# A change to a kernel

A Trainium2 kernel in raw Bass. Each change is traced through the code before it is run; then its result is given, and at the end why.

## The inputs

From the reference program:

~~~python
kernel_name = 'mk_decoder_preln_d2_seqx_r4_22b0cf'
~~~

The reference program's inputs, by name, type and shape:

~~~text
x: float32 [4, 1024, 256]
ctx_1024: float32 [4, 154, 256]
L0_attn_qkv_w: float32 [256, 768]
L0_attn_qkv_b: float32 [768]
L0_attn_w1_write: float32 [256, 64]
L0_attn_w2_write: float32 [256, 64]
L0_attn_w1_read: float32 [256, 64]
L0_attn_w2_read: float32 [256, 64]
L0_attn_kv_geo_w: float32 [256, 512]
L0_attn_out_w: float32 [256, 256]
L0_attn_out_b: float32 [256]
L0_attn_kv_gate: float32 []
L0_attn_mem_scale: float32 [16]
L0_attn_decay_logits: float32 [16]
L0_xattn_Wq: float32 [256, 256]
L0_xattn_bq: float32 [256]
L0_xattn_Wk: float32 [256, 256]
L0_xattn_bk: float32 [256]
L0_xattn_Wv: float32 [256, 256]
L0_xattn_bv: float32 [256]
L0_xattn_Wo: float32 [256, 256]
L0_xattn_bo: float32 [256]
L0_ffn_w1: float32 [1024, 256]
L0_ffn_conv_w: float32 [1024, 1, 3]
L0_ffn_conv_b: float32 [1024]
L0_ffn_w2: float32 [256, 1024]
L1_attn_w_in: float32 [768, 256]
L1_attn_b_in: float32 [768]
L1_attn_w_out: float32 [256, 256]
L1_attn_b_out: float32 [256]
L1_xattn_Wq: float32 [256, 256]
L1_xattn_bq: float32 [256]
L1_xattn_Wk: float32 [256, 256]
L1_xattn_bk: float32 [256]
L1_xattn_Wv: float32 [256, 256]
L1_xattn_bv: float32 [256]
L1_ffn_router_w: float32 [16, 256]
L1_ffn_router_bias: float32 [16]
L1_ffn_up_proj: float32 [16, 256, 128]
L1_ffn_gate_proj: float32 [16, 256, 128]
L1_ffn_down_proj: float32 [16, 128, 256]
L1_ffn_sh_gate: float32 [256, 256]
L1_ffn_sh_up: float32 [256, 256]
L1_ffn_sh_down: float32 [256, 256]
~~~

## The kernel

This version passes the check below. Parts that the changes do not touch are left out, as marked.

~~~python
import math
from contextlib import ExitStack, contextmanager
from itertools import zip_longest
import numpy as np
import concourse.bass as bass
import concourse.mybir as mybir
F32 = mybir.dt.float32
BF16 = mybir.dt.bfloat16
U32 = mybir.dt.uint32
ALU = mybir.AluOpType
ACT = mybir.ActivationFunctionType
AX = mybir.AxisListType
P = 128
B, T, D, S = 4, 1024, 256, 154
NT = T // P
KD = D // P
H, DH = 16, 16
HG = 4
NG = H // HG
GW = HG * DH
HP = P // HG
HALF = 512
PARTS = 6
NR = PARTS * DH
EARLY = 4
NM = 3
HID = 1024
NH = HID // P
NE, ED = 16, 128
PAIRS = 21
CR = 7 * H
CTX = (128, S - 128)
FULL = (128,) * NT
ROUND = 12582912.0
LN_EPS = 1e-5
NEG = -1e30
J_SIGN = (1.0, -1.0, 1.0, 1.0, -1.0, 1.0)
class Token:
    def __init__(self, sem, count, loops):
        self.sem, self.count, self.loops = sem, count, loops
class Counts:
    def __init__(self, nc, per_trip):
        self.nc, self.per_trip = nc, per_trip
        self.count, self.loops, self.made, self.waited = {}, (), 0, {}
    def add(self, sem, n):
        self.count[sem] = self.count.get(sem, 0) + n
        return Token(sem, self.count[sem], self.loops)
# ... lines 48 to 50 left out
        before = dict(self.count)
# ... lines 52 to 62 left out
    def wait(self, engine, who, token):
        assert self.loops[:len(token.loops)] == token.loops, "a token of a loop that has ended"
        key = (who, token.sem.name)
        if key in self.waited and self.waited[key] >= (len(token.loops), token.count):
            return
        self.waited[key] = (len(token.loops), token.count)
# ... lines 69 to 78 left out
        def restart():
            self.nc.all_engine_barrier()
            for e, sems in engines:
                for s in sems:
                    e.sem_clear(s)
            self.nc.all_engine_barrier()
            self.count, self.waited = {}, {}
            for e, sems in engines[:-1]:
                e.sem_inc(sems[0], 1)
                self.add(sems[0], 1)
# ... lines 89 to 92 left out
class Engine:
    def __init__(self, counts, engine, sem):
        self.counts, self.engine, self.sem = counts, engine, sem
        engine.sem_inc(sem, 1)
        counts.add(sem, 1)
    def after(self, *tokens):
        for t in tokens:
            if t is not None:
                self.counts.wait(self.engine, self.sem.name, t)
    def done(self, instruction):
        instruction.then_inc(self.sem, 1)
        return self.counts.add(self.sem, 1)
    def now(self):
        return self.counts.add(self.sem, 0)
    def back(self, n):
        t = self.now()
        return Token(t.sem, t.count - n, t.loops)
    def own(self, instruction):
        t = self.done(instruction)
        self.after(t)
        return t
class Ring:
    def __init__(self, n, width=1, first=0):
        self.n, self.width, self.first, self.at, self.free = n, width, first, 0, [None] * n
    def take(self, engine):
        slot = self.at % self.n
        self.at += 1
        if self.free[slot] is not None:
            engine.after(self.free[slot])
        self.free[slot] = None
        return slot
    def release(self, slot, token):
        self.free[slot] = token
    def place(self, slot):
        return self.first + slot * self.width
class Area:
    def __init__(self, whole, words):
        self.whole, self.words, self.at = whole, words, 0
    def reset(self):
        self.at = 0
    def take(self, *shape, dtype=F32):
        n = math.prod(shape)
        words = n if dtype == F32 else n // 2
        assert self.at + words <= self.words, (self.at + words, self.words)
        v = self.whole[:, self.at:self.at + words]
        self.at += words
        if dtype != F32:
            v = v.bitcast(dtype)
        if len(shape) == 1:
            return v
        names = "abcde"[:len(shape)]
        sizes = dict(zip(names[1:], shape[1:]))
        return v.rearrange(f"p ({' '.join(names)}) -> p {' '.join(names)}", **sizes)
def spread(ap, axis, n):
    v = ap.unsqueeze(axis)
    shape = list(v.shape)
    shape[axis] = n
    return v.broadcast_to(shape)
def widen(ap, n):
    shape = list(ap.shape)
    shape[-1] = n
    return ap.broadcast_to(shape)
def build_program(nc, io, per_trip):
    c = Counts(nc, per_trip)
    ctx = ExitStack()
    with ctx:
        sem = lambda name: ctx.enter_context(nc.semaphore(name))
        sb = lambda name, *shape, dtype=F32: ctx.enter_context(nc.sbuf_tensor(name, [P, *shape], dtype))
        pe = Engine(c, nc.tensor, sem("pe_done"))
        act = Engine(c, nc.scalar, sem("act_done"))
# ... lines 163 to 168 left out
        ready = Engine(c, nc.vector, sem("group_ready"))
        sp = nc.sync
        owned = [(e.engine, (e.sem,)) for e in (pe, act, dve, pool, ready)] + \
            [(sp, (sem_x, sem_row, *sem_expert, sem_comb, sem_out))]
        def load(dst, src, s):
            sp.dma_start(dst, src).then_inc(s, 16)
            return c.add(s, 16)
        def sp_after(*tokens):
            for t in tokens:
                c.wait(sp, "sp", t)
        psum = ctx.enter_context(nc.psum_tensor("psum", [P, 8, HALF], F32))
        bank = lambda k: psum[:, k, :]
        banks = lambda k, n: psum[:, k:k + n, :]
        resident = {}
# ... lines 183 to 185 left out
        ident = resident["ident"]
# ... lines 187 to 195 left out
        xn = sb("xn", NT, D)
        xT = sb("xT", KD, 1 + T)
        ctxT = sb("ctxT", KD, S)
        gate = sb("gate", NT, H)
        small = sb("small", 512)
        words = (nc.sbuf_bytes_remaining - 256) // 4
        area = Area(sb("work", words), words)
        def phase():
            nc.all_engine_barrier()
            area.reset()
# ... lines 206 to 216 left out
        for k, (w, wq) in enumerate(((w1f, w1q), (w2f, w2q))):
# ... lines 218 to 226 left out
            dve.own(nc.vector.tensor_scalar(mean, bank(k)[:, 0:1], 1.0 / (D * HID), 1e-5,
                                            ALU.mult, ALU.max))
            dve.own(nc.vector.reciprocal(small[:, 2 + k:3 + k], mean))
            dve.own(nc.vector.tensor_scalar(flat, flat, small[:, 2 + k:3 + k], ROUND, ALU.mult, ALU.add))
            dve.own(nc.vector.tensor_scalar(flat, flat, ROUND, -1.0, ALU.subtract, ALU.max))
            dve.own(nc.vector.tensor_scalar(out, flat, 1.0, None, ALU.min))
        act.after(last)
        a = act.done(nc.scalar.activation(decay[0:CR, :], resident["logit_rows"][0:CR, :], ACT.Sigmoid))
        a = act.done(nc.scalar.activation(small[:, 16:32], resident["logits"][:, :], ACT.Sigmoid))
        dve.after(a)
        dve.own(nc.vector.tensor_tensor(mem_decay[:, :], small[:, 16:32], resident["mem_scale"][:, :], ALU.mult))
        def square_root(v, n, eps, at):
            s0, s1, s2 = (small[:, at + j * n:at + (j + 1) * n] for j in range(3))
            t = dve.own(nc.vector.tensor_scalar(s2, v, eps, None, ALU.add))
            act.after(t)
            t = act.done(nc.scalar.activation(s0, s2, ACT.Sqrt))
            dve.after(t)
            dve.own(nc.vector.tensor_scalar(s0, s0, 1e-18, None, ALU.max))
            dve.own(nc.vector.reciprocal(s1, s0))
            dve.own(nc.vector.tensor_tensor(s1, s1, s2, ALU.mult))
            dve.own(nc.vector.tensor_tensor(s0, s0, s1, ALU.add))
            dve.own(nc.vector.tensor_scalar(s0, s0, 0.5, None, ALU.mult))
            return s0
        def layer_norm():
            stats, mv = small[:, 128:128 + 6 * NT], small[:, 192:192 + 2 * NT]
            for i in range(NT):
                t = dve.done(nc.vector.bn_stats(stats[:, 6 * i:6 * i + 6], x[:, i, :]))
            dve.after(t)
            for i in range(NT):
                t = dve.done(nc.vector.bn_aggr(mv[:, 2 * i:2 * i + 2], stats[:, 6 * i:6 * i + 6]))
            dve.after(t)
            mv2 = mv.rearrange("p (i two) -> p two i", two=2)
            root = square_root(mv2[:, 1, :], NT, LN_EPS, 256)
            rstd = small[:, 320:320 + NT]
            dve.own(nc.vector.reciprocal(rstd, root))
            return [dve.done(nc.vector.tensor_scalar(xn[:, i, :], x[:, i, :], mv[:, 2 * i:2 * i + 1],
                                                     rstd[:, i:i + 1], ALU.subtract, ALU.mult))
                    for i in range(NT)]
        def turn_xn(ready):
            for j in range(NT // 2):
                pe.after(ready[2 * j + 1])
                for a in range(2):
                    for k in range(KD):
                        ins = nc.tensor.transpose(bank(j)[:, (2 * a + k) * P:(2 * a + k + 1) * P],
                                                  xn[:, 2 * j + a, k * P:(k + 1) * P], ident[:, :])
                turned = pe.done(ins)
                act.after(turned)
                dst = xT[:, :, 1 + 2 * P * j:1 + 2 * P * (j + 1)].rearrange("p k (a c) -> p a k c", a=2)
                for a in range(2):
                    act.done(nc.scalar.copy(dst[:, a], bank(j)[:, 2 * a * P:2 * (a + 1) * P]
                                            .rearrange("p (k c) -> p k c", k=KD)))
        def norm_phase():
            turn_xn(layer_norm())
            phase()
        def x_tile(i, k):
            return xT[:, k, 1 + P * i:1 + P * (i + 1)]
        def ctx_tile(i, k):
            return ctxT[:, k, P * i:P * i + CTX[i]]
        def project(out, tile, rows, w, ready=None):
            for k in range(KD):
                ins = nc.tensor.matmul(out, tile(k), w[:, k, :], start=(k == 0), stop=(k == KD - 1))
            return pe.done(ins)
        def add_bias(dst, src, bias, token, ring, slot):
            dve.after(token)
            t = dve.done(nc.vector.tensor_tensor(dst, src, bias, ALU.add))
            ring.release(slot, t)
            return t
        def attention(q_all, k_all, v_all, keys, causal, oT):
            ns = len(keys)
            nk = sum(keys)
            first_rows, rows = NR, NR + NM
            parts = [area.take(NT * HG, PARTS, DH, dtype=BF16) for _ in range(2)]
            ahead = [area.take(HG, T, dtype=BF16) for _ in range(2)]
            qT, kT = (area.take(HG, T, dtype=BF16) for _ in range(2))
            V = area.take(ns, HG, HP)
            probs = area.take(4, 2, HALF)
            low = area.take(HALF)
            kept, low_turned = xT[:, 0, 1:1 + T].rearrange("p (half t) -> p half t", half=2), xT[:, 1, 1:1 + HALF]
            idle = xn[:, :, :].rearrange("p i d -> p (i d)").rearrange("p (four i d) -> p four i d", four=4, i=NT)
            tops = small[:, 0:2 * HG * NT].rearrange("p (h i two) -> p h i two", h=HG, two=2)
            top, top_rest = small[:, 64:96], small[:, 96:128]
            top_bf = small[:, 128:128 + 48].bitcast(BF16).rearrange("p (a b) -> p a b", b=NM)
            pool.own(nc.gpsimd.memset(kT[NR:rows, :, :], 1.0))
            pool.own(nc.gpsimd.memset(V, 1.0))
            dve.own(nc.vector.memset(small[:, 0:2 * HG * NT], -3e38))
            def split(e, g, by=None):
                eng, ops = (dve, nc.vector) if (by or (dve, pool)[e]) is dve else (pool, nc.gpsimd)
                src, n = ((q_all, NT), (k_all, ns))[e]
                flat, r = (idle[:, 2 * e + j, 0:n, :].rearrange("p i (h d) -> p (i h) d", d=DH) for j in range(2))
                part = parts[e][:, 0:n * HG]
                high, mid, last = ((0, 1, 2), (3, 4), 5) if e == 0 else ((0, 3, 5), (1, 4), 2)
                turned = pe.now()
                def step(op, *args):
                    def run():
                        eng.after(eng.now(), turned)
                        eng.done(op(*args))
                    return run
                at = lambda j: part[:, :, j, :]
                copy, minus = ops.tensor_copy, ops.tensor_tensor
                return [step(copy, idle[:, 2 * e, 0:n, :], src[:, :, bass.ds(g * GW, GW)]),
                        step(copy, at(high[0]), flat),
                        step(minus, r, flat, at(high[0]), ALU.subtract),
                        step(copy, at(mid[0]), r),
                        step(minus, at(last), r, at(mid[0]), ALU.subtract),
                        step(copy, at(high[1]), at(high[0])),
                        step(copy, at(high[2]), at(high[0])),
                        step(copy, at(mid[1]), at(mid[0]))]
            def first_pass(following, cut_keys=None, cut_queries=None):
                ring = Ring(3, first=4)
                turned, last = {}, {}
                cut, copied = (cut_queries or dve.now(), cut_keys or pool.now()), ready.now()
                def turn(e, h):
                    sizes = FULL if e == 0 else keys
                    pe.after(cut[e])
                    slot = ring.take(pe)
                    dst = bank(ring.place(slot)).bitcast(BF16)
                    for i, size in enumerate(sizes):
                        src = parts[e][0:size, i * HG + h].rearrange("p a b -> p (a b)")
                        ins = nc.tensor.transpose(dst[0:NR, i * P:i * P + size], src, ident_bf[0:size, 0:size])
                    act.after(pe.done(ins), copied)
                    turned[h] = act.done(nc.scalar.copy(ahead[e][0:NR, h, 0:sum(sizes)], dst[0:NR, 0:sum(sizes)]))
                    ring.release(slot, turned[h])
# ... lines 349 to 378 left out
                def turn_top(h):
                    pe.after(last[h])
                    slot = ring.take(pe)
                    dst = bank(ring.place(slot)).bitcast(BF16)
                    for i in range(NT):
                        ins = nc.tensor.transpose(dst[NR:rows, i * P:(i + 1) * P], top_bf[:, h * NT + i, :], ident_bf[:, :])
                    act.after(pe.done(ins))
                    to = qT if h == HG - 1 else ahead[0]
                    ring.release(slot, act.done(nc.scalar.copy(to[NR:rows, h, :], dst[NR:rows, 0:T])))
                def split_keys():
                    for run in split(1, following):
                        run()
# ... lines 391 to 413 left out
            def finish(tail, scored):
                def bring(e, heads, r):
                    dve.after(scored, filled)
                    ready.done(nc.vector.tensor_copy((qT, kT)[e][0:r, heads, :], ahead[e][0:r, heads, :]))
                filled = act.now()
                act.after(scored)
                brings = [(1, slice(0, 2), NR), (1, slice(2, 4), NR), (0, slice(0, 2), rows), (0, slice(2, 3), rows),
                          (0, slice(3, 4), NR)]
                for (piece, *args), b in zip_longest(tail, brings):
                    piece(*args)
                    if b:
                        bring(*b)
# ... lines 426 to 486 left out
                        def run(stage, t=t, stages=stages):
                            op, *args = stages[stage]
                            dve.after(t, dve.now())
                            dve.done(op(*args))
# ... lines 491 to 496 left out
                def some_side():
                    run[0] = min(run[0] + 1, places)
                    upto = min(len(side), -(-len(side) * run[0] // places))
                    for piece, *args in side[min(run[1], upto):upto]:
                        piece(*args)
                    run[1] = max(run[1], upto)
                    if pending:
                        piece, arg = pending.pop(0)
                        piece(arg)
# ... lines 506 to 526 left out
            for e in (1, 0):
                for run in split(e, 0, by=dve):
                    run()
            side, tail = first_pass(1, dve.now())
            for piece, *args in side:
                piece(*args)
            finish(tail, pe.now())
            pe.after(pool.now())
            with c.loop(NG - 1) as g:
                group(g, True)
            group(NG - 1, False)
            phase()
        def out_project(oT, w, bias):
            ring = Ring(8)
            for i in range(NT):
                slot = ring.take(pe)
                for g in range(NG):
                    ins = nc.tensor.matmul(bank(slot)[:, 0:D], oT[:, g, P * i:P * (i + 1)], w[:, g, :],
                                           start=(g == 0), stop=(g == NG - 1))
                dve.after(pe.done(ins))
                dve.own(nc.vector.tensor_tensor(x[:, i, :], x[:, i, :], bank(slot)[:, 0:D], ALU.add))
                t = dve.done(nc.vector.tensor_tensor(x[:, i, :], x[:, i, :], bias[:, :], ALU.add))
                ring.release(slot, t)
            phase()
        def gated_projections(qkv):
            lines = xn[:, :, :]
            fresh = area.take(NT, 2 * D)
            proj, evacuated = Ring(4), {}
            def project_tile(i):
                for w0, w1, weights, dst in ((0, D, resident["qkv"], qkv), (D, 3 * D, resident["qkv"], qkv),
                                             (0, 2 * D, resident["kv_geo"], fresh)):
                    slot = proj.take(pe)
                    t = project(bank(slot)[:, 0:w1 - w0], lambda k: x_tile(i, k), P, weights[:, :, w0:w1])
                    act.after(t)
                    evacuated[i] = act.done(nc.scalar.copy(dst[:, i, w0:w1], bank(slot)[:, 0:w1 - w0]))
                    proj.release(slot, evacuated[i])
                pool.after(evacuated[i])
                pool.done(nc.gpsimd.tensor_tensor(qkv[:, i, :], qkv[:, i, :], resident["qkv_b"][:, :], ALU.add))
            for i in range(NT):
                at = bank(4 + i // 2)[:, 256 * (i % 2):256 * (i % 2 + 1)]
                for k in range(KD):
                    nc.tensor.matmul(at[:, 0:64], xT[:, k, P * i:P * (i + 1)], resident["geo"][:, k, 0:64],
                                     start=(k == 0), stop=(k == KD - 1))
                for k in range(KD):
                    ins = nc.tensor.matmul(at[:, 64:256], x_tile(i, k), resident["geo"][:, k, 64:256],
                                           start=(k == 0), stop=(k == KD - 1))
                if i % 2:
                    act.after(pe.done(ins))
                    copied = act.done(nc.scalar.copy(lines[:, i - 1:i + 1, :].rearrange("p a c -> p (a c)"), bank(4 + i // 2)))
            dve.after(copied)
            for i in range(0, 2):
                project_tile(i)
            pts = lines.rearrange("p i (w r) -> p (i w) r", w=2).rearrange("p n (two c h) -> p n two c h", two=2, c=4)
            one, two = pts[:, :, 0], pts[:, :, 1]
            LN_pair = area.take(2, 2 * NT, 6 * H)
            L, N = (LN_pair[:, a].rearrange("p n (k h) -> p n k h", k=6) for a in range(2))
            LN = area.take(2 * NT, 6, H)
            for i, (k0, n) in enumerate(((0, 3), (3, 2), (5, 1))):
                dve.done(nc.vector.tensor_tensor(L[:, :, k0:k0 + n, :], spread(one[:, :, i, :], 2, n),
                                                 two[:, :, i + 1:4, :], ALU.mult))
                t = dve.done(nc.vector.tensor_tensor(N[:, :, k0:k0 + n, :], one[:, :, i + 1:4, :],
                                                     spread(two[:, :, i, :], 2, n), ALU.mult))
# ... lines 589 to 665 left out
            nc.all_engine_barrier()
        def column_to_rows(columns, dst):
            diag = area.take(NT, P)
            for i in range(NT):
                t = dve.done(nc.vector.tensor_scalar(diag[:, i, :], ident[:, :], columns[:, i:i + 1], None, ALU.mult))
            pe.after(t)
            for i in range(NT):
                ins = nc.tensor.matmul(banks(6, 2).rearrange("p a b -> p (a b)")[:, P * i:P * (i + 1)], ones[:, :],
                                       diag[:, i, :], start=True, stop=True)
            t = pe.done(ins)
            act.after(t)
            return act.done(nc.scalar.copy(dst, banks(6, 2).rearrange("p a b -> p (a b)")))
        def quantiser(top, inverse, scale, w_inverse):
            dve.own(nc.vector.tensor_scalar(top, top, 1e-5, None, ALU.max))
            dve.own(nc.vector.reciprocal(scale, top))
            dve.own(nc.vector.tensor_scalar(scale, scale, 127.0, None, ALU.mult))
            dve.own(nc.vector.tensor_scalar(inverse, top, 1.0 / 127.0, w_inverse, ALU.mult, ALU.mult))
        def bit_ffn():
            hid_flat = area.take(NH * (T + 2))
            hid = hid_flat.rearrange("p (m t) -> p m t", m=NH)
            conv = area.take(NH, T)
            whole = area.take(T)
            xqT = area.take(KD, T, dtype=BF16)
            xqb = hid_flat[:, 0:NT * D // 2].bitcast(BF16).rearrange("p (i d) -> p i d", i=NT)
            hq = hid_flat[:, 2 * (T + 2):2 * (T + 2) + NH * T // 2].bitcast(BF16).rearrange("p (m t) -> p m t", m=NH)
            top, inv, scale = (small[:, 400 + NT * j:400 + NT * (j + 1)] for j in range(3))
            t = layer_norm()[-1]
            dve.after(t)
            dve.own(nc.vector.tensor_reduce(top, xn[:, :, :], AX.X, ALU.max, apply_absolute_value=True))
            quantiser(top, inv, scale, wscale[:, 0:1])
            for i in range(NT):
                t = dve.done(nc.vector.tensor_scalar(xn[:, i, :], xn[:, i, :], scale[:, i:i + 1], ROUND, ALU.mult, ALU.add))
            dve.after(t)
            t = dve.done(nc.vector.tensor_scalar(xqb, xn[:, :, :], ROUND, None, ALU.subtract))
            pe.after(t)
            for k in range(KD):
                dst = bank(k).bitcast(BF16)
                for i in range(NT):
                    ins = nc.tensor.transpose(dst[:, P * i:P * (i + 1)], xqb[:, i, P * k:P * (k + 1)], ident_bf[:, :])
                act.after(pe.done(ins))
                turned = act.done(nc.scalar.copy(xqT[:, k, :], dst))
            spread_done = column_to_rows(inv, whole)
            dve.after(turned, spread_done)
            for col in (0, T + 1):
                dve.done(nc.vector.memset(hid[:, :, col:col + 1], 0.0))
            ring = Ring(6)
            pe.after(turned)
            w, hi = resident["conv_w"], hid[:, 0, 0:T]
            middle, filled = {}, {}
# ... lines 715 to 727 left out
            def convolve(m):
                dve.after(middle[m])
                dve.own(nc.vector.scalar_tensor_tensor(out=conv[:, m, :], in0=hid[:, m, 0:T], scalar=w[:, m, 0:1],
                                                       in1=conv[:, m, :], op0=ALU.mult, op1=ALU.add))
                t = dve.done(nc.vector.scalar_tensor_tensor(out=conv[:, m, :], in0=hid[:, m, 2:2 + T], scalar=w[:, m, 2:3],
                                                            in1=conv[:, m, :], op0=ALU.mult, op1=ALU.add))
                act.after(t)
                act.own(nc.scalar.activation(conv[:, m, :], conv[:, m, :], ACT.Silu))
                filled[m] = act.done(nc.scalar.activation(hid[:, m, 0:T], conv[:, m, :], ACT.Abs))
            def raise_top(m):
                dve.after(filled[m], dve.now())
                return dve.done(nc.vector.tensor_tensor(hi, hi, hid[:, m, 0:T], ALU.max))
# ... lines 740 to 759 left out
            for m in range(NH):
                dve.own(nc.vector.tensor_tensor(conv[:, m, :], conv[:, m, :], whole, ALU.mult))
                done.append(dve.done(nc.vector.tensor_scalar(hq[:, m, :], conv[:, m, :],
                                                             ROUND, ROUND, ALU.add, ALU.subtract)))
            products = []
            for m in range(NH):
                pe.after(done[m])
                for i in range(NT):
                    ins = nc.tensor.matmul(bank(i)[:, 0:D], hq[:, m, P * i:P * (i + 1)], w2q[:, m, :],
                                           start=(m == 0), stop=(m == NH - 1), skip_group_check=True)
                    if m == NH - 1:
                        products.append(pe.done(ins))
            for i in range(NT):
                dve.after(products[i])
                dve.done(nc.vector.scalar_tensor_tensor(out=x[:, i, :], in0=bank(i)[:, 0:D], scalar=inv[:, i:i + 1],
                                                        in1=x[:, i, :], op0=ALU.mult, op1=ALU.add))
            phase()
        def wide_attention():
            qT, kT = area.take(KD, T), area.take(KD, S)
            v = area.take(2, D)
            ring = Ring(8)
            for m in range(KD):
                for half in range(2):
                    slot = ring.take(pe)
                    for k in range(KD):
                        ins = nc.tensor.matmul(bank(slot), resident["wide_q"][:, k, P * m:P * (m + 1)],
                                               xT[:, k, 1 + HALF * half:1 + HALF * (half + 1)],
                                               start=(k == 0), stop=(k == KD - 1))
                    act.after(pe.done(ins))
                    t = act.done(nc.scalar.activation(qT[:, m, HALF * half:HALF * (half + 1)], bank(slot), ACT.Identity,
                                                      bias=resident["wide_qb"][:, m:m + 1]))
                    ring.release(slot, t)
                slot = ring.take(pe)
                for k in range(KD):
                    ins = nc.tensor.matmul(bank(slot)[:, 0:S], resident["wide_k"][:, k, P * m:P * (m + 1)], ctxT[:, k, :],
                                           start=(k == 0), stop=(k == KD - 1))
                act.after(pe.done(ins))
                t = act.done(nc.scalar.activation(kT[:, m, :], bank(slot)[:, 0:S], ACT.Identity,
                                                  bias=resident["wide_kb"][:, m:m + 1]))
                ring.release(slot, t)
            for i, n in enumerate(CTX):
                slot = ring.take(pe)
                t = project(bank(slot)[0:n, 0:D], lambda k: ctx_tile(i, k), n, resident["wide_v"])
                add_bias(v[0:n, i, :], bank(slot)[0:n, 0:D], resident["wide_vb"][0:n, :], t, ring, slot)
            pe.after(act.now(), dve.now())
            E = area.take(2, S)
            ET = area.take(2, 2, P)
            top, rsum = small[:, 400:408], small[:, 408:416]
            scale = D ** -0.5
            taken = [None, None]
            for i in range(NT):
                e = i % 2
                s_bank, t_bank, o_bank = bank(e), bank(2 + e), bank(4 + e)
                pe.after(taken[e])
                for k in range(KD):
                    ins = nc.tensor.matmul(s_bank[:, 0:S], qT[:, k, P * i:P * (i + 1)], kT[:, k, :],
                                           start=(k == 0), stop=(k == KD - 1))
                dve.after(pe.done(ins))
                dve.own(nc.vector.tensor_reduce(top[:, i:i + 1], s_bank[:, 0:S], AX.X, ALU.max))
                t = dve.own(nc.vector.tensor_scalar(top[:, i:i + 1], top[:, i:i + 1], -scale, None, ALU.mult))
                act.after(t)
                t = act.done(nc.scalar.activation(E[:, e, :], s_bank[:, 0:S], ACT.Exp, bias=top[:, i:i + 1],
                                                  scale=scale, accum_out=rsum[:, i:i + 1]))
                pe.after(t)
                nc.tensor.transpose(t_bank[:, 0:P], E[:, e, 0:P], ident[:, :])
                ins = nc.tensor.transpose(t_bank[0:CTX[1], P:2 * P], E[:, e, P:S], ident[:, :])
                act.after(pe.done(ins))
                act.done(nc.scalar.copy(ET[:, e, 0, :], t_bank[:, 0:P]))
                t = act.done(nc.scalar.copy(ET[0:CTX[1], e, 1, :], t_bank[0:CTX[1], P:2 * P]))
                pe.after(t)
                for j, n in enumerate(CTX):
                    ins = nc.tensor.matmul(o_bank[:, 0:D], ET[0:n, e, j, :], v[0:n, j, :], start=(j == 0), stop=(j == 1))
                dve.after(pe.done(ins))
                dve.own(nc.vector.reciprocal(rsum[:, i:i + 1], rsum[:, i:i + 1]))
                taken[e] = dve.done(nc.vector.scalar_tensor_tensor(out=x[:, i, :], in0=o_bank[:, 0:D], scalar=rsum[:, i:i + 1],
                                                                   in1=x[:, i, :], op0=ALU.mult, op1=ALU.add))
            phase()
        def experts(b):
            logits, onehot, comb = area.take(NT, NE), area.take(NT, NE), area.take(NT, NE)
            best = area.take(NT, 8)
            index = area.take(NT, 8).bitcast(U32)
            p = area.take(4, NT)
            combT = area.take(T)
            sets = [[area.take(KD, ED), area.take(KD, ED), area.take(D), area.take(T)] for _ in range(2)]
            act_buf, hid = area.take(2, HALF), area.take(2, HALF)
            out = banks(4, 4).rearrange("p k (two d) -> p (k two) d", two=2)
            pair = Ring(2, 2)
            hid_free = [None, None]
            waiting = []
            def load_weights(parity, e):
                wg, wu, wd, _ = sets[parity]
                s = sem_expert[parity]
                load(wg, io["w_gate"][bass.ds(e, 1)].rearrange("a k p e -> p (a k) e"), s)
                load(wu, io["w_up"][bass.ds(e, 1)].rearrange("a k p e -> p (a k) e"), s)
                load(wd, io["w_down"][bass.ds(e, 1)].rearrange("a p d -> p (a d)"), s)
            def load_row(parity, e):
                return load(sets[parity][3], io["combine"][bass.ds(e, 1), :].broadcast_to([P, T]), sem_expert[parity])
            def down():
                if not waiting:
                    return
                half, wd, ready, first, last = waiting.pop()
                pe.after(ready)
                for i in range(4):
                    tile = 4 * half + i
                    ins = nc.tensor.matmul(out[:, tile, :], hid[:, half, P * i:P * (i + 1)], wd,
                                           start=(first and tile % 2 == 0), stop=last, skip_group_check=True)
                hid_free[half] = pe.done(ins)
            def unit(half, weights, weight, ready, first=False, last=False):
                wg, wu, wd = weights
                slot = pair.take(pe)
                at = pair.place(slot)
                pe.after(ready)
                for j, w in ((0, wg), (1, wu)):
                    for k in range(KD):
                        ins = nc.tensor.matmul(bank(at + j), w[:, k, :], xT[:, k, 1 + HALF * half:1 + HALF * (half + 1)],
                                               start=(k == 0), stop=(k == KD - 1))
                    if j == 0:
# ... lines 877 to 881 left out
                t = dve.own(nc.vector.tensor_tensor(hid[:, half, :], act_buf[:, half, :], bank(at + 1), ALU.mult))
                pair.release(slot, t)
                act_free[half] = t
                if weight is not None:
                    dve.after(ready)
                    t = dve.done(nc.vector.tensor_tensor(hid[:, half, :], hid[:, half, :],
                                                         weight[:, HALF * half:HALF * (half + 1)], ALU.mult))
                waiting.append((half, wd, t, first, last))
            act_free = [None, None]
            shared = [(resident["sh_gate"][:, :, ED * j:ED * (j + 1)], resident["sh_up"][:, :, ED * j:ED * (j + 1)],
                       resident["sh_down"][:, j, :]) for j in range(2)]
            load_weights(0, 0)
            load_weights(1, 1)
            for i in range(NT):
                for k in range(KD):
                    ins = nc.tensor.matmul(bank(4)[:, NE * i:NE * (i + 1)], x_tile(i, k), resident["router"][:, k, :],
                                           start=(k == 0), stop=(k == KD - 1))
            dve.after(pe.done(ins))
            t = dve.own(nc.vector.tensor_tensor(logits, bank(4)[:, 0:NT * NE].rearrange("p (i e) -> p i e", e=NE),
                                                spread(resident["router_b"][:, :], 1, NT), ALU.add))
            for i in range(NT):
                t = dve.done(nc.vector.max(best[:, i, :], logits[:, i, :]))
            dve.after(t)
            t = dve.done(nc.vector.tensor_tensor(p[:, 0, :], best[:, :, 1], best[:, :, 0], ALU.subtract))
            act.after(t)
            exponential = act.done(nc.scalar.activation(p[:, 1, :], p[:, 0, :], ACT.Exp))
            for i in range(NT):
                t = dve.done(nc.vector.max_index(index[:, i, :], best[:, i, :], logits[:, i, :]))
            unit(0, shared[0], None, None, first=True)
            dve.after(t, exponential)
            chosen = area.take(2, NT)
            dve.done(nc.vector.tensor_copy(chosen, index[:, :, 0:2].rearrange("p i two -> p two i")))
            dve.own(nc.vector.tensor_scalar(p[:, 0, :], p[:, 1, :], 1.0, None, ALU.add))
            dve.own(nc.vector.reciprocal(p[:, 2, :], p[:, 0, :]))
# ... lines 916 to 934 left out
            load_row(1, 1)
            def expert(parity, ready, replace=None):
                for half in range(2):
                    unit(half, sets[parity][0:3], sets[parity][3], ready)
                    if half == 0 and replace is not None:
                        sp_after(pe.now())
                        load_weights(1 - parity, replace)
                        ready_next = load_row(1 - parity, replace)
                return ready_next if replace is not None else None
            def units_before():
                hid_free[:] = [pe.now()] * 2
                act_free[:] = pair.free = [dve.back(2)] * 2
                half, wd, _, first, last = waiting.pop()
                waiting.append((half, wd, dve.now(), first, last))
            expert(0, ready)
            with c.loop(NE // 2 - 1) as j:
# ... lines 951 to 960 left out
            for i in range(NT):
                t = dve.done(nc.vector.tensor_tensor(x[:, i, :], x[:, i, :], out[:, i, :], ALU.add))
            sp_after(t)
            load(io["out"][bass.ds(b, 1)].rearrange("b (i p) d -> p (b i) d", p=P), x[:, :, :], sem_out)
            sp_after(c.add(sem_out, 0))
            phase()
        with c.fresh_loop(B, owned) as b:
            area.reset()
            ctx_rows = area.take(2, D)
            load(x[:, :, :], io["x"][bass.ds(b, 1)].rearrange("b (i p) d -> p (b i) d", p=P), sem_x)
            for i, n in enumerate(CTX):
                t = load(ctx_rows[0:n, i:i + 1, :], io["ctx"][bass.ds(b, 1), P * i:P * i + n, :].rearrange("b p d -> p b d"), sem_x)
            pe.after(t)
            for k in range(KD):
                for i, n in enumerate(CTX):
                    ins = nc.tensor.transpose(bank(7)[:, k * 256 + P * i:k * 256 + P * i + n],
                                              ctx_rows[0:n, i, P * k:P * (k + 1)], ident[0:n, 0:n])
            act.after(pe.done(ins))
            act.done(nc.scalar.copy(ctxT[:, :, :], bank(7).rearrange("p (k s) -> p k s", k=KD)[:, :, 0:S]))
            dve.after(t)
            norm_phase()
            qkv = area.take(NT, 3 * D)
            mark = area.at
            gated_projections(qkv)
            area.at = mark
            oT = area.take(NG, T)
            attention(qkv[:, :, 0:D], qkv[:, :, D:2 * D], qkv[:, :, 2 * D:3 * D], FULL, True, oT)
            out_project(oT, resident["out0"], resident["out0_b"])
            norm_phase()
            oT = area.take(NG, T)
            q = area.take(NT, D)
            kv = area.take(2, 2 * D)
            mark = area.at
            ring = Ring(8)
            kraw, qraw, t1, t2 = area.take(2, D), area.take(NT, D), area.take(NT * H, 8), area.take(NT * H, 8)
            for i in range(NT):
                slot = ring.take(pe)
                t = project(bank(slot)[:, 0:D], lambda k: x_tile(i, k), P, resident["cross_q"])
                add_bias(qraw[:, i, :], bank(slot)[:, 0:D], resident["cross_qb"][:, :], t, ring, slot)
            for i, n in enumerate(CTX):
                slot = ring.take(pe)
                t = project(bank(slot)[0:n, :], lambda k: ctx_tile(i, k), n, resident["cross_kv"])
                add_bias(kraw[0:n, i, :], bank(slot)[0:n, 0:D], resident["cross_kvb"][0:n, 0:D], t, ring, slot)
                dve.after(add_bias(kv[0:n, i, D:2 * D], bank(slot)[0:n, D:2 * D], resident["cross_kvb"][0:n, D:2 * D], t, ring, slot))
            def rotate(who, ops, dst, src, i0, i1, n=P):
                even = lambda v, o: v[0:n, i0:i1, 0:D].rearrange("p i (h f two) -> p two i h f", f=8, two=2)[:, o]
                xe, xo = even(src, 0), even(src, 1)
                cos, sin = (spread(resident[name][0:n, i0:i1, :], 2, H) for name in ("cos", "sin"))
                a1, a2 = (v[0:n, H * i0:H * i1, :].rearrange("p (i h) f -> p i h f", h=H) for v in (t1, t2))
                for o, (u, v, op) in enumerate(((cos, sin, ALU.subtract), (sin, cos, ALU.add))):
                    who.done(ops.tensor_tensor(a1, xe, u, ALU.mult))
                    who.own(ops.tensor_tensor(a2, xo, v, ALU.mult))
                    who.own(ops.tensor_tensor(even(dst, o), a1, a2, op))
            queries = dve.back(4)
            pool.after(queries)
            rotate(pool, nc.gpsimd, q, qraw, 6, NT)
            for i, n in enumerate(CTX):
                rotate(dve, nc.vector, kv, kraw, i, i + 1, n)
            rotate(dve, nc.vector, q, qraw, 2, 6)
            rotate(dve, nc.vector, q, qraw, 0, 2)
            nc.all_engine_barrier()
            area.at = mark
            attention(q, kv[:, :, 0:D], kv[:, :, D:2 * D], CTX, True, oT)
            out_project(oT, resident["cross_o"], resident["cross_ob"])
            bit_ffn()
            norm_phase()
            qkv = area.take(NT, 3 * D)
            oT = area.take(NG, T)
            mark = area.at
            ring = Ring(8)
            for i in range(NT):
                for a, w in ((0, D), (D, 2 * D)):
                    slot = ring.take(pe)
                    t = project(bank(slot)[:, 0:w], lambda k: x_tile(i, k), P, resident["qkv1"][:, :, a:a + w])
                    add_bias(qkv[:, i, a:a + w], bank(slot)[:, 0:w], resident["qkv1_b"][:, a:a + w], t, ring, slot)
            nc.all_engine_barrier()
            area.at = mark
            attention(qkv[:, :, 0:D], qkv[:, :, D:2 * D], qkv[:, :, 2 * D:3 * D], FULL, False, oT)
            out_project(oT, resident["out1"], resident["out1_b"])
            norm_phase()
            wide_attention()
            norm_phase()
            experts(b)
def tiles(w):
    return np.ascontiguousarray(w.reshape(w.shape[0] // P, P, -1).transpose(1, 0, 2))
def rows(v, n=P):
    return np.ascontiguousarray(np.tile(v.reshape(1, -1), (n, 1)))
def head_rows(w):
    n = w.shape[1]
    out = np.zeros((HG, HP, NG, n), np.float32)
    out[:, :DH] = w.reshape(NG, HG, DH, n).transpose(1, 2, 0, 3)
    return out.reshape(P, NG, n)
# ... lines 1053 to 1056 left out
    slot = 0
# ... lines 1058 to 1066 left out
def kernel(**i):
# ... lines 1068 to 1074 left out
    resident = {
        **constants(),
        "geo": tiles(np.concatenate([points(i[L0 + n]) for n in ("w1_write", "w2_write", "w1_read", "w2_read")], 1)),
        "qkv": tiles(i[L0 + "qkv_w"]), "qkv_b": rows(i[L0 + "qkv_b"]), "kv_geo": tiles(i[L0 + "kv_geo_w"]),
        "out0": head_rows(i[L0 + "out_w"]), "out0_b": rows(i[L0 + "out_b"]),
        "kv_gate": scalar(i[L0 + "kv_gate"]), "mem_scale": rows(i[L0 + "mem_scale"]), "logits": rows(logit),
        "logit_rows": np.ascontiguousarray(np.tile(logit, P // H).reshape(P, 1)),
# ... lines 1082 to 1101 left out
    def write(per_trip):
        nc = bacc.Bacc("TRN2", target_bir_lowering=False, num_devices=1)
        io = {k: nc.dram_tensor("in_" + k, v.shape, F32, kind="ExternalInput").ap() for k, v in arrays.items()}
        io["combine"] = nc.dram_tensor("combine", (NE, T), F32, kind="Internal").ap()
        io["out"] = nc.dram_tensor("out", (B, T, D), F32, kind="ExternalOutput").ap()
        build_program(nc, io, per_trip)
        return nc
# ... lines 1109 to 1113 left out
~~~

## The check

Each version is built for the chip and then run in the instruction-level simulator with its race detector on. The run must end, and the outputs must be finite and agree with the reference within bounds. A version can fail by a data race, a semaphore race, a deadlock, NaN or inf, wrong values, a read of memory that it has not written, or a refusal by the build. The simulator fills memory that was never written with NaN and refuses most reads of bytes that still belong to an earlier tile.

## Change 1, to the kernel above

~~~diff
--- before.py
+++ after.py
@@ -247,38 +247,40 @@
             dve.own(nc.vector.tensor_tensor(s0, s0, s1, ALU.add))
             dve.own(nc.vector.tensor_scalar(s0, s0, 0.5, None, ALU.mult))
             return s0
-        def layer_norm():
-            stats, mv = small[:, 128:128 + 6 * NT], small[:, 192:192 + 2 * NT]
-            for i in range(NT):
-                t = dve.done(nc.vector.bn_stats(stats[:, 6 * i:6 * i + 6], x[:, i, :]))
+        stats, mv, rstd = small[:, 128:128 + 6 * NT], small[:, 192:192 + 2 * NT], small[:, 320:320 + NT]
+        normed, turned_x = [None] * NT, [None] * (NT // 2)
+        def completed(i):
+            dve.after(dve.now())
+            t = dve.done(nc.vector.bn_stats(stats[:, 6 * i:6 * i + 6], x[:, i, :]))
+            n = NT // 2
+            if (i + 1) % n:
+                return
+            i0 = i + 1 - n
             dve.after(t)
-            for i in range(NT):
-                t = dve.done(nc.vector.bn_aggr(mv[:, 2 * i:2 * i + 2], stats[:, 6 * i:6 * i + 6]))
+            for j in range(i0, i0 + n):
+                t = dve.done(nc.vector.bn_aggr(mv[:, 2 * j:2 * j + 2], stats[:, 6 * j:6 * j + 6]))
             dve.after(t)
-            mv2 = mv.rearrange("p (i two) -> p two i", two=2)
-            root = square_root(mv2[:, 1, :], NT, LN_EPS, 256)
-            rstd = small[:, 320:320 + NT]
-            dve.own(nc.vector.reciprocal(rstd, root))
-            return [dve.done(nc.vector.tensor_scalar(xn[:, i, :], x[:, i, :], mv[:, 2 * i:2 * i + 1],
-                                                     rstd[:, i:i + 1], ALU.subtract, ALU.mult))
-                    for i in range(NT)]
-        def turn_xn(ready):
+            variance = mv[:, 2 * i0:2 * (i0 + n)].rearrange("p (i two) -> p two i", two=2)[:, 1, :]
+            root = square_root(variance, n, LN_EPS, 256 + 3 * i0)
+            dve.own(nc.vector.reciprocal(rstd[:, i0:i0 + n], root))
+            for j in range(i0, i0 + n):
+                normed[j] = dve.done(nc.vector.tensor_scalar(xn[:, j, :], x[:, j, :], mv[:, 2 * j:2 * j + 1],
+                                                             rstd[:, j:j + 1], ALU.subtract, ALU.mult))
+        def turn_xn(j):
+            pe.after(normed[2 * j + 1])
+            for a in range(2):
+                for k in range(KD):
+                    ins = nc.tensor.transpose(bank(j)[:, (2 * a + k) * P:(2 * a + k + 1) * P],
+                                              xn[:, 2 * j + a, k * P:(k + 1) * P], ident[:, :])
+            act.after(pe.done(ins))
+            dst = xT[:, :, 1 + 2 * P * j:1 + 2 * P * (j + 1)].rearrange("p k (a c) -> p a k c", a=2)
+            turned_x[j] = act.done(nc.scalar.copy(dst, bank(j).rearrange("p (a k c) -> p a k c", a=2, k=KD)))
+        def turn_all():
             for j in range(NT // 2):
-                pe.after(ready[2 * j + 1])
-                for a in range(2):
-                    for k in range(KD):
-                        ins = nc.tensor.transpose(bank(j)[:, (2 * a + k) * P:(2 * a + k + 1) * P],
-                                                  xn[:, 2 * j + a, k * P:(k + 1) * P], ident[:, :])
-                turned = pe.done(ins)
-                act.after(turned)
-                dst = xT[:, :, 1 + 2 * P * j:1 + 2 * P * (j + 1)].rearrange("p k (a c) -> p a k c", a=2)
-                for a in range(2):
-                    act.done(nc.scalar.copy(dst[:, a], bank(j)[:, 2 * a * P:2 * (a + 1) * P]
-                                            .rearrange("p (k c) -> p k c", k=KD)))
-        def norm_phase():
-            turn_xn(layer_norm())
-            phase()
+                turn_xn(j)
+            area.reset()
         def x_tile(i, k):
+            pe.after(turned_x[i // 2])
             return xT[:, k, 1 + P * i:1 + P * (i + 1)]
         def ctx_tile(i, k):
             return ctxT[:, k, P * i:P * i + CTX[i]]
@@ -291,7 +293,7 @@
             t = dve.done(nc.vector.tensor_tensor(dst, src, bias, ALU.add))
             ring.release(slot, t)
             return t
-        def attention(q_all, k_all, v_all, keys, causal, oT):
+        def attention(q_all, k_all, v_all, keys, causal, oT, out_bias):
             ns = len(keys)
             nk = sum(keys)
             first_rows, rows = NR, NR + NM
@@ -308,6 +310,7 @@
             top_bf = small[:, 128:128 + 48].bitcast(BF16).rearrange("p (a b) -> p a b", b=NM)
             pool.own(nc.gpsimd.memset(kT[NR:rows, :, :], 1.0))
             pool.own(nc.gpsimd.memset(V, 1.0))
+            pool.done(nc.gpsimd.tensor_tensor(x[:, :, :], x[:, :, :], spread(out_bias[:, :], 1, NT), ALU.add))
             dve.own(nc.vector.memset(small[:, 0:2 * HG * NT], -3e38))
             def split(e, g, by=None):
                 eng, ops = (dve, nc.vector) if (by or (dve, pool)[e]) is dve else (pool, nc.gpsimd)
@@ -536,18 +539,23 @@
                 group(g, True)
             group(NG - 1, False)
             phase()
-        def out_project(oT, w, bias):
-            ring = Ring(8)
+        def out_project(oT, w, turn):
+            ring = Ring(4, first=4)
             for i in range(NT):
                 slot = ring.take(pe)
                 for g in range(NG):
-                    ins = nc.tensor.matmul(bank(slot)[:, 0:D], oT[:, g, P * i:P * (i + 1)], w[:, g, :],
+                    ins = nc.tensor.matmul(bank(ring.place(slot))[:, 0:D], oT[:, g, P * i:P * (i + 1)], w[:, g, :],
                                            start=(g == 0), stop=(g == NG - 1))
                 dve.after(pe.done(ins))
-                dve.own(nc.vector.tensor_tensor(x[:, i, :], x[:, i, :], bank(slot)[:, 0:D], ALU.add))
-                t = dve.done(nc.vector.tensor_tensor(x[:, i, :], x[:, i, :], bias[:, :], ALU.add))
-                ring.release(slot, t)
-            phase()
+                ring.release(slot, dve.done(nc.vector.tensor_tensor(x[:, i, :], x[:, i, :], bank(ring.place(slot))[:, 0:D], ALU.add)))
+                completed(i)
+                if turn and i == NT - 2:
+                    turn_xn(0)
+                    turn_xn(1)
+            if turn:
+                turn_xn(2)
+                turn_xn(3)
+            area.reset()
         def gated_projections(qkv):
             lines = xn[:, :, :]
             fresh = area.take(NT, 2 * D)
@@ -564,6 +572,7 @@
                 pool.done(nc.gpsimd.tensor_tensor(qkv[:, i, :], qkv[:, i, :], resident["qkv_b"][:, :], ALU.add))
             for i in range(NT):
                 at = bank(4 + i // 2)[:, 256 * (i % 2):256 * (i % 2 + 1)]
+                x_tile(i, 0)
                 for k in range(KD):
                     nc.tensor.matmul(at[:, 0:64], xT[:, k, P * i:P * (i + 1)], resident["geo"][:, k, 0:64],
                                      start=(k == 0), stop=(k == KD - 1))
@@ -689,8 +698,7 @@
             xqb = hid_flat[:, 0:NT * D // 2].bitcast(BF16).rearrange("p (i d) -> p i d", i=NT)
             hq = hid_flat[:, 2 * (T + 2):2 * (T + 2) + NH * T // 2].bitcast(BF16).rearrange("p (m t) -> p m t", m=NH)
             top, inv, scale = (small[:, 400 + NT * j:400 + NT * (j + 1)] for j in range(3))
-            t = layer_norm()[-1]
-            dve.after(t)
+            dve.after(normed[-1])
             dve.own(nc.vector.tensor_reduce(top, xn[:, :, :], AX.X, ALU.max, apply_absolute_value=True))
             quantiser(top, inv, scale, wscale[:, 0:1])
             for i in range(NT):
@@ -773,8 +781,10 @@
                 dve.after(products[i])
                 dve.done(nc.vector.scalar_tensor_tensor(out=x[:, i, :], in0=bank(i)[:, 0:D], scalar=inv[:, i:i + 1],
                                                         in1=x[:, i, :], op0=ALU.mult, op1=ALU.add))
-            phase()
+                completed(i)
+            turn_all()
         def wide_attention():
+            pe.after(*turned_x)
             qT, kT = area.take(KD, T), area.take(KD, S)
             v = area.take(2, D)
             ring = Ring(8)
@@ -833,7 +843,8 @@
                 dve.own(nc.vector.reciprocal(rsum[:, i:i + 1], rsum[:, i:i + 1]))
                 taken[e] = dve.done(nc.vector.scalar_tensor_tensor(out=x[:, i, :], in0=o_bank[:, 0:D], scalar=rsum[:, i:i + 1],
                                                                    in1=x[:, i, :], op0=ALU.mult, op1=ALU.add))
-            phase()
+                completed(i)
+            turn_all()
         def experts(b):
             logits, onehot, comb = area.take(NT, NE), area.take(NT, NE), area.take(NT, NE)
             best = area.take(NT, 8)
@@ -890,6 +901,7 @@
             act_free = [None, None]
             shared = [(resident["sh_gate"][:, :, ED * j:ED * (j + 1)], resident["sh_up"][:, :, ED * j:ED * (j + 1)],
                        resident["sh_down"][:, j, :]) for j in range(2)]
+            sp_after(turned_x[-1])
             load_weights(0, 0)
             load_weights(1, 1)
             for i in range(NT):
@@ -978,15 +990,17 @@
             act.after(pe.done(ins))
             act.done(nc.scalar.copy(ctxT[:, :, :], bank(7).rearrange("p (k s) -> p k s", k=KD)[:, :, 0:S]))
             dve.after(t)
-            norm_phase()
+            for i in range(NT):
+                completed(i)
+            turn_all()
             qkv = area.take(NT, 3 * D)
             mark = area.at
             gated_projections(qkv)
             area.at = mark
             oT = area.take(NG, T)
-            attention(qkv[:, :, 0:D], qkv[:, :, D:2 * D], qkv[:, :, 2 * D:3 * D], FULL, True, oT)
-            out_project(oT, resident["out0"], resident["out0_b"])
-            norm_phase()
+            attention(qkv[:, :, 0:D], qkv[:, :, D:2 * D], qkv[:, :, 2 * D:3 * D], FULL, True, oT,
+                      resident["out0_b"])
+            out_project(oT, resident["out0"], True)
             oT = area.take(NG, T)
             q = area.take(NT, D)
             kv = area.take(2, 2 * D)
@@ -1020,10 +1034,9 @@
             rotate(dve, nc.vector, q, qraw, 0, 2)
             nc.all_engine_barrier()
             area.at = mark
-            attention(q, kv[:, :, 0:D], kv[:, :, D:2 * D], CTX, True, oT)
-            out_project(oT, resident["cross_o"], resident["cross_ob"])
+            attention(q, kv[:, :, 0:D], kv[:, :, D:2 * D], CTX, True, oT, resident["cross_ob"])
+            out_project(oT, resident["cross_o"], False)
             bit_ffn()
-            norm_phase()
             qkv = area.take(NT, 3 * D)
             oT = area.take(NG, T)
             mark = area.at
@@ -1035,11 +1048,10 @@
                     add_bias(qkv[:, i, a:a + w], bank(slot)[:, 0:w], resident["qkv1_b"][:, a:a + w], t, ring, slot)
             nc.all_engine_barrier()
             area.at = mark
-            attention(qkv[:, :, 0:D], qkv[:, :, D:2 * D], qkv[:, :, 2 * D:3 * D], FULL, False, oT)
-            out_project(oT, resident["out1"], resident["out1_b"])
-            norm_phase()
+            attention(qkv[:, :, 0:D], qkv[:, :, D:2 * D], qkv[:, :, 2 * D:3 * D], FULL, False, oT,
+                      resident["out1_b"])
+            out_project(oT, resident["out1"], True)
             wide_attention()
-            norm_phase()
             experts(b)
 def tiles(w):
     return np.ascontiguousarray(w.reshape(w.shape[0] // P, P, -1).transpose(1, 0, 2))
~~~

### Trace

**Step 1. Inventory of the diff.**
- `layer_norm` becomes `completed(i)`: statistics per tile, and a normalisation per four tiles. It touches `small` 128:176, 192:208, 256:280 and 320:328, plus `xn`, `normed`, and one ACT Sqrt per half.
- `turn_xn(j)` transposes into bank j and makes one ACT copy into `xT`, recorded in `turned_x[j]`. `turn_all` runs four of these and calls `area.reset()` with no barrier. `norm_phase` is gone.
- `x_tile` adds `pe.after(turned_x[i // 2])`.
- `attention` takes `out_bias`, and GPSIMD adds it to all of `x`.
- `out_project` uses banks 4 to 7, calls `completed(i)`, issues turns 0 and 1 after tile 6 and turns 2 and 3 at the end, and has no `phase()`.
- `gated_projections` calls `x_tile(i, 0)` before the geo matmuls.
- `bit_ffn` waits on `normed[-1]`, and its tail runs `completed` and `turn_all`.
- `wide_attention` waits on all of `turned_x`, and its tail runs `completed` and `turn_all`.
- `experts` adds `sp_after(turned_x[-1])`.
- The main body drops the `norm_phase()` calls and their barriers.

**Step 2. Does the halved normalisation index correctly?**
With n = 4, i0 is 0 at i = 3 and 4 at i = 7. The square-root scratch is 256:268, then 268:280, and the second does not reach `rstd` at 320. `variance` is four columns of stride 2. `dve.after(dve.now())` precedes each `bn_stats`, so the update of `x[:, i]` has landed. `dve.after(t)` stands before and after the `bn_aggr` group, and `square_root` hands off to ACT and back with tokens. `normed[2j+1]` covers tiles 2j and 2j+1. Sound.

**Step 3. Is the merged ACT copy legal and right?**
PSUM block (2a + k) holds tile a, chunk k. The source view `p (a k c)` matches that order, and the destination has free dims a, k, c with steps 128, 1025, 1. Three free dims fit the pattern layout that the Trainium skill gives, and the 512 fp32 values are exactly one bank. It closes.

**Step 4. The GPSIMD bias add.**
All operands are in SBUF and the bias is spread by a zero step. Each attention follows an all-engine barrier: at the end of `gated_projections`, before the cross call, and before the third call. It ends with `phase()`. The printed attention code has no other access to `x`; `group` is partly left out. Nothing printed conflicts.

**Step 5. `out_project` order.**
PE tiles 0 to 3 use banks 4 to 7; tile 4 waits for the DVE release of slot 0. ACT's stream is Sqrt (i = 3), copy 0, copy 1, Sqrt (i = 7), copy 2, copy 3. Could this cycle? Copies 0 and 1 need transposes that need only `normed[1]` and `normed[3]`, both complete after the first Sqrt. Sqrt (i = 7) then follows. No deadlock.

A side fact: `normed[7]` depends on Sqrt (i = 7), which is behind copies 0 and 1 on ACT. ACT is strict FIFO, so PE's wait on `normed[7]` in `turn_xn(3)` also orders copies 0 and 1. It orders neither copy 2 nor copy 3, since these come after that Sqrt.

**Step 6. First use after the load: `gated_projections`.**
The geo loop writes banks 4 to 7 and calls `x_tile(i, 0)` for i up to 7, so PE has waited for `turned_x[0..3]` before `Ring(4)` puts projections in banks 0 to 3. Bank 7, formerly read for `ctxT`, is written at i = 6, after `turned_x[3]`, a later ACT token. The shifted column `P*i` belongs to a pair waited for earlier. `lines` overwrites `xn` only after a PE token behind all transposes. Ordered.

**Step 7. Cross projection after the first `out_project`. Who frees banks 2 and 3?**
The old `norm_phase()` ended in a barrier, so all the ACT copies had ended before `ring = Ring(8)` began at bank 0. That barrier is gone. The code is now:
`slot = ring.take(pe)`
`t = project(bank(slot)[:, 0:D], lambda k: x_tile(i, k), P, resident["cross_q"])`
A new `Ring` has `free = [None] * n`, so the first eight takes wait for nothing. Only `x_tile` waits.
- i = 0: bank 0, waits on `turned_x[0]`, which is the copy out of bank 0. Good.
- i = 1: bank 1, waits on `turned_x[0]`. Copy 1 reads bank 1, but step 5 shows it ordered through `normed[7]`.
- i = 2: bank 2, waits on `turned_x[2 // 2]` = `turned_x[1]`. Bank 2 is read by copy 2, whose token is `turned_x[2]`.
- i = 3: bank 3, waits on `turned_x[1]`; its reader is copy 3, token `turned_x[3]`.
- i = 4: first wait on `turned_x[2]`, after bank 2 has been rewritten.

Is there another path from copy 2 to the i = 2 matmul? PE's last foreign waits are `normed[5]`, `normed[7]`, `turned_x[0]` and `turned_x[1]`. The `add_bias` calls make DVE wait for PE, not PE for ACT. `sum` of ring releases reaches PE only at slot reuse, i = 8 onward. So the PE write of bank 2 and the ACT read of bank 2 are unordered, and likewise for bank 3. All partitions are shared. PE's in-order queue orders transposes against matmuls only, not against ACT's read.

The Trainium skill says a TensorE write and a ScalarE read of one bank and quadrant must be guarded by a semaphore. This pair is not.

**Step 8. The qkv1 projection after `bit_ffn`.**
It is a fresh `Ring(8)` with two slots per tile. i = 0 takes banks 0 and 1 and waits only on `turned_x[0]`. Here all four copies come after the last Sqrt in `turn_all`, so the write to bank 1 is unordered with copy 1. At i = 1, banks 2 and 3 are written, again with only `turned_x[0]`. The same defect, met later.

**Step 9. Remaining places.**
`wide_attention` waits on `*turned_x` before its ring. In its tail, PE has waited for the tile-7 `ET` copies, so banks 0 to 3 are idle before `turn_xn`. `experts` runs its router over all tiles, waiting on every `turned_x`, before units use banks 0 to 3; bank 4 is behind `normed[7]`. The weight DMAs wait on `turned_x[-1]`, which follows the area's last readers. `bit_ffn` first writes the area after DVE has waited for the last output matmul. In its tail, banks 0 to 3 are read by DVE before the `normed` tokens that the transposes wait for. `queries = dve.back(4)` still counts four context adds. The left-out parts of `fresh_loop` and `bit_ffn` do not bear on step 7.

**Step 10. Weighing.**
Numbers and indices look right, nothing deadlocks, and area reuse is ordered by PE's later tokens. What remains is the lost barrier before two `Ring(8)` uses. The first met is bank 2 in the cross query projection, then bank 3, then the qkv1 banks. Timing may keep the accesses apart in practice, leaving values right, but no semaphore orders them, and the race detector is on. The forecast is a data race on PSUM between the ACT copy in `turn_xn(2)` and the PE projection of tile 2.

Verdict before the run: it fails with a data race (chance of passing: 6 in 100).

### Result

The version failed with a data race.

~~~text
PsumBankConflict: PSUM bank conflict (core 0): Activation READ(psum) and the earlier PE WRITE(psum) both use PSUM bank 2, partitions 0-31, and nothing orders them: the earlier instruction is PE instruction #1444 and engine Activation is only synchronized with PE instructions through #1434.
Prior Instruction I-2965 :  PE Matmult out=[dt.float32@psum_set+1024:[[4096, 128], [1, 256]]] in=[dt.float32@cross_q_set+256:[[512, 128], [1, 256]], dt.float32@xT_set+1282:[[2050, 128], [1, 128]]] start_tensor_calc=False stop_tensor_calc=True tile_size=(128, 128) tile_position=(0, 0)  update:S[pe_done]++1
Current Instruction I-2946 : ACT TensorCopy wait:S[pe_done]>=436 out=[dt.float32@xT_set+513:[[2050, 128], [128, 2], [1025, 2], [1, 128]]] in=[dt.float32@psum_set+1024:[[4096, 128], [1, 512]]]  update:S[act_done]++1
~~~

## Trying a fix

Step 7 found it: PE #1444 is tile 2's second matmul (`psum_set+1024` is bank 2, `xT_set+1282` is tile 2), and the Activation read (`xT_set+513`) is `turn_xn(2)`'s copy. Each slot must carry its bank's copy token; step 8's qkv1 ring needs the same.

~~~diff
--- before.py
+++ after.py
@@ -1007,4 +1007,5 @@
             mark = area.at
             ring = Ring(8)
+            ring.free[0:NT // 2] = turned_x
             kraw, qraw, t1, t2 = area.take(2, D), area.take(NT, D), area.take(NT * H, 8), area.take(NT * H, 8)
             for i in range(NT):
@@ -1042,4 +1043,5 @@
             mark = area.at
             ring = Ring(8)
+            ring.free[0:NT // 2] = turned_x
             for i in range(NT):
                 for a, w in ((0, D), (D, 2 * D)):
~~~

`take` now makes PE wait for the copy out of banks 0 to 3 before each is rewritten; banks 4 to 7 are already behind `normed[7]`. The copies depend only on transposes issued earlier, so no cycle arises, and `queries = dve.back(4)` counts DVE instructions, which are unchanged. The slice assignment copies the tokens, so `turned_x` itself stays intact. A second fault hidden in left-out lines or in a later phase is the remaining risk; a pass is likely. Chance of passing: 83 in 100.

The patched version passed the check.

The run confirms that the patched version is clean under the check; it was not run on a chip. The patch cures the fault and keeps the change without its barriers; PE gives up only starting a projection in a bank whose copy still runs. In the cross projection slots 2 and 3 needed their tokens; slots 0 and 1 were already ordered. The qkv1 hunk mends step 8's places but was not tested alone.

## Why change 1 failed

The deciding rule is in the message and in the Trainium skill's page on PSUM: a TensorE write and a ScalarE read of one bank and quadrant need a semaphore between them. Before the change `norm_phase` ended in `phase()`, whose `all_engine_barrier` separated the two. On a chip an overlap raises PSUM_COLLISION and can corrupt the read; not run.

The trace in hindsight. Step 7 decided it, and the message confirms the pair that it named. Step 5's order of copies 0 and 1 through `normed[7]` holds by the ACT token that DVE waits for, so bank 1 is safe in the cross projection.

Step 8's second fault, which begins at bank 1 in the qkv1 projection, is present in the failing code but was not shown by a run, because the check stopped earlier. The patched version lacks it through its second `ring.free[0:NT // 2] = turned_x`.

Step 9's acceptance of `experts` agrees with the code and with the pass: the patch adds no wait there. Step 4 rests partly on left-out lines of `group`; the patched version keeps the same bias add and passes.

To carry over. When a barrier between phases is replaced by tokens, check each PSUM bank that a fresh ring hands out against the last access to that bank, read or write, by each other engine; a wait for the operand's tile need not cover the bank being overwritten.
